# A change to a kernel

A Trainium2 kernel in Tile for eight cores. Each change is traced through the code before it is run; then its result is given, and at the end why.

## The inputs

From the reference program:

~~~python
kernel_name = 'mk_adaln_d1_jaxref_r8_c24b73'
~~~

The reference program's inputs, by name, type and shape, before any split over the cores:

~~~text
L0_attn_x: bfloat16 [4, 512, 256]
L0_attn_wq: bfloat16 [256, 256]
L0_attn_wk: bfloat16 [256, 256]
L0_attn_wv: bfloat16 [256, 256]
L0_attn_wo: bfloat16 [256, 256]
L0_ffn_gate_w: bfloat16 [32, 256]
L0_ffn_gate_up_proj: bfloat16 [32, 192, 256]
L0_ffn_down_proj: bfloat16 [32, 256, 96]
L0_ffn_shared_gate_w: bfloat16 [512, 256]
L0_ffn_shared_up_w: bfloat16 [512, 256]
L0_ffn_shared_down_w: bfloat16 [256, 512]
L0_ffn_shared_expert_gate_w: bfloat16 [1, 256]
L0_c: bfloat16 [4, 256]
L0_wmod: bfloat16 [256, 1536]
~~~

## The kernel

This version passes the check below.

~~~python
import concourse.bass as bass
import concourse.tile as tile
from concourse import mybir
from concourse.masks import make_identity
AF = mybir.ActivationFunctionType
ALU = mybir.AluOpType
AX = mybir.AxisListType
ET = mybir.EngineType
BF = mybir.dt.bfloat16
F32 = mybir.dt.float32
I32 = mybir.dt.int32
HEADROOM = 80.0
MAX_SPREAD = 148.0
FLAG_AT = 0.99
GROUPS = [list(range(8))]
def input_shard_spec():
    allc = ("core_a", "core_b", "hbm")
    return {
        "L0_attn_x": (("core_a", "core_b"), None, None),
        "L0_c": (("core_a", "core_b"), None),
        "L0_ffn_gate_up_proj": (allc, None, None),
        "L0_ffn_down_proj": (allc, None, None),
        "L0_ffn_shared_gate_w": (allc, None),
        "L0_ffn_shared_up_w": (allc, None),
        "L0_ffn_shared_down_w": (None, allc),
    }
def kernel(tc, ins, outs):
    nc = tc.nc
    x = ins["L0_attn_x"]
    wq, wk, wv, wo = (ins["L0_attn_w" + s] for s in "qkvo")
    gw = ins["L0_ffn_gate_w"]
    gu = ins["L0_ffn_gate_up_proj"]
    dn = ins["L0_ffn_down_proj"]
    sgw, suw, sdw = ins["L0_ffn_shared_gate_w"], ins["L0_ffn_shared_up_w"], ins["L0_ffn_shared_down_w"]
    segw = ins["L0_ffn_shared_expert_gate_w"]
    cin, wmod = ins["L0_c"], ins["L0_wmod"]
    out = outs[0]
    import contextlib
    with contextlib.ExitStack() as st:
        man = contextlib.ExitStack()
        man.enter_context(tc.manual_schedule(engines={ET.PE, ET.Activation, ET.DVE, ET.Pool}))
        cp = st.enter_context(tc.tile_pool(name="const", bufs=1))
        wp = st.enter_context(tc.tile_pool(name="work", bufs=2))
        pa = st.enter_context(tc.tile_pool(name="pacc", bufs=2, space=bass.MemoryType.PSUM))
        pt = st.enter_context(tc.tile_pool(name="ptp", bufs=2, space=bass.MemoryType.PSUM))
        pbig = contextlib.ExitStack()
        pb = pbig.enter_context(tc.tile_pool(name="pbig", bufs=2, space=bass.MemoryType.PSUM))
        def big(dt=F32):
            return pb.tile([128, 1024], dt, name="big", tag="big")
        def acc():
            return pa.tile([128, 512], F32, name="acc", tag="acc")
        def tp(shape, dt):
            return pt.tile(shape, dt, name="tp", tag="tp")
        x_sb = cp.tile([128, 4, 256], BF, name="x_sb")
        xv = x[0].rearrange("(t p) d -> p t d", p=128)
        nc.sync.dma_start(out=x_sb[:, 0:2], in_=xv[:, 0:2])
        nc.scalar.dma_start(out=x_sb[:, 2:4], in_=xv[:, 2:4])
        w_sb = {nm: cp.tile([128, 2, 256], BF, name="w_sb_" + nm) for nm in "kqvo"}
        def wload(eng, nm, w):
            eng.dma_start(out=w_sb[nm][:], in_=w.rearrange("(b p) i -> p b i", p=128))
        cT = cp.tile([128, 2], BF, name="cT")
        nc.scalar.dma_start(out=cT[:], in_=cin[0].rearrange("(k p) -> p k", p=128))
        wload(nc.sync, "k", wk)
        wload(nc.scalar, "q", wq)
        wm = cp.tile([128, 2, 1536], BF, name="wm")
        wmv = wmod.rearrange("(k p) j -> p k j", p=128)
        gu_sb = cp.tile([128, 6, 256], BF, name="gu_sb")
        nc.sync.dma_start(out=gu_sb[:], in_=gu.rearrange("e n d -> (e n) d").rearrange("(j p) d -> p j d", p=128))
        nc.sync.dma_start(out=wm[:, :, 0:512], in_=wmv[:, :, 0:512])
        nc.scalar.dma_start(out=wm[:, :, 512:1536], in_=wmv[:, :, 512:1536])
        wload(nc.sync, "v", wv)
        dn_sb = cp.tile([128, 4, 2, 96], BF, name="dn_sb")
        nc.sync.dma_start(out=dn_sb[:].rearrange("p e b f -> p (e b) f"),
                          in_=dn.rearrange("e n d -> (e n) d").rearrange("(j p) d -> p j d", p=128))
        sh_sb = cp.tile([128, 256], BF, name="sh_sb")
        nc.sync.dma_start(out=sh_sb[0:64], in_=sgw[:, :])
        nc.sync.dma_start(out=sh_sb[64:128], in_=suw[:, :])
        sd_sb = cp.tile([128, 2, 64], BF, name="sd_sb")
        nc.sync.dma_start(out=sd_sb[:], in_=sdw.rearrange("(b p) f -> p b f", p=128))
        gw_sb = cp.tile([33, 256], BF, name="gw_sb")
        nc.sync.dma_start(out=gw_sb[0:32], in_=gw[:, :])
        nc.sync.dma_start(out=gw_sb[32:33], in_=segw[:, :])
        wload(nc.sync, "o", wo)
        pid_sp = nc.sync.partition_id()
        own_sp = pid_sp % 2
        x_own = cp.tile([128, 2, 256], BF, name="x_own")
        nc.sync.dma_start(out=x_own[:], in_=x[0, bass.ds(own_sp * 256, 256), :].rearrange("(t p) d -> p t d", p=128))
        own_pe = nc.tensor.partition_id() % 2
        own_off = own_pe * 256
        wz = cp.tile([128, 512], BF, name="wz")
        ws = cp.tile([128, 1], F32, name="ws")
        wqT = cp.tile([128, 2, 16, 32], BF, name="wqT")
        wkT = cp.tile([128, 2, 16, 32], BF, name="wkT")
        identf = cp.tile([128, 128], F32, name="identf")
        ident = cp.tile([128, 128], BF, name="ident")
        mhalf = cp.tile([128, 4], F32, name="mhalf")
        ones16 = cp.tile([128, 1], F32, name="ones16")
        head = cp.tile([128, 1], F32, name="head")
        hmask = cp.tile([128, 4, 32], BF, name="hmask")
        bones = cp.tile([128, 80], F32, name="bones")
        bo4 = cp.tile([128, 4], F32, name="bo4")
        vaug = cp.tile([128, 4, 16, 17], BF, name="vaug")
        sel = cp.tile([33, 9, 128], BF, name="sel")
        modB = cp.tile([128, 6], F32, name="modB")
        gb = cp.tile([128, 256], F32, name="gb")
        gbr = cp.tile([128, 256], F32, name="gbr")
        gbm = cp.tile([128, 256], F32, name="gbm")
        gbn = cp.tile([128, 256], F32, name="gbn")
        screp = cp.tile([128, 2, 128], BF, name="screp")
        woT = cp.tile([128, 2, 256], BF, name="woT")
        gwf = cp.tile([33, 256], F32, name="gwf")
        gwT = cp.tile([128, 2, 33], F32, name="gwT")
        gs_sb = cp.tile([128, 4, 4, 128], BF, name="gs_sb")
        ds_sb = cp.tile([128, 4, 256], BF, name="ds_sb")
        mv = cp.tile([128, 4, 2], F32, name="mv")
        h_tok = cp.tile([128, 4, 256], BF, name="h_tok")
        rstd = cp.tile([128, 4], F32, name="rstd")
        vcp, acp, gcp = nc.vector.tensor_copy, nc.scalar.copy, nc.gpsimd.tensor_copy
        def warm(n, cols=512):
            p = pt.tile([128, 512], F32, name="tp", tag="tp")
            for _ in range(n):
                nc.tensor.matmul(p[:, 0:cols], wz[:, 0:128], wz[:, 0:cols], start=True, stop=True)
        nc.vector.memset(wz[:], 0.0)
        nc.scalar.activation(ws[:], wz[:, 0:1], AF.Tanh)
        make_identity(nc, identf[:])
        nc.gpsimd.memset(mhalf[:], -0.5)
        nc.gpsimd.memset(bones[:], 0.0)
        nc.gpsimd.memset(hmask[:], 0.0)
        warm(6)
        nc.vector.memset(wkT[:], 0.0)
        nc.vector.memset(wqT[:], 0.0)
        nc.vector.memset(sel[:], 0.0)
        bst = [cp.tile([128, 6], F32, name=f"bst{i}") for i in range(4)]
        def bn(i):
            nc.vector.bn_stats(bst[i][:], x_sb[:, i, :])
        def aggr(i):
            nc.vector.bn_aggr(mv[:, i, :], bst[i][:])
        def rs(i):
            nc.vector.tensor_scalar(rstd[:, i:i + 2], mv[:, i:i + 2, 1], 1e-5, None, op0=ALU.add)
            nc.gpsimd.tensor_tensor(rstd[:, i:i + 2], rstd[:, i:i + 2], mhalf[:, 0:2], op=ALU.pow)
        def norm(i):
            nc.vector.tensor_scalar(h_tok[:, i, :], x_sb[:, i, :], mv[:, i, 0:1], rstd[:, i:i + 1],
                                    op0=ALU.subtract, op1=ALU.mult)
        def wtr(nm):
            p = tp([128, 2, 256], BF)
            for k in range(2):
                for b in range(2):
                    nc.tensor.transpose(p[:, k, b * 128:(b + 1) * 128], w_sb[nm][:, b, k * 128:(k + 1) * 128], ident[:])
            return p
        def wev(p, dst, padded, engs):
            for k in range(2):
                if padded:
                    engs[k](dst[:, k, :, 0:16], p[:, k, :].rearrange("p (h d) -> p h d", d=16))
                else:
                    engs[k](dst[:, k, :], p[:, k, :])
        bn(0)
        bn(1)
        vcp(ident[:], identf[:])
        aggr(0)
        aggr(1)
        bn(2)
        rs(0)
        bn(3)
        aggr(2)
        hc = cp.tile([128, 2], F32, name="hc")
        nc.vector.tensor_scalar(hc[:], cT[:], 0.5, None, op0=ALU.mult)
        aggr(3)
        thc = cp.tile([128, 2], F32, name="thc")
        nc.scalar.activation(thc[:], cT[:], AF.Tanh, scale=0.5)
        sc = cp.tile([128, 2], BF, name="sc")
        nc.vector.scalar_tensor_tensor(sc[:], thc[:], 1.0, hc[:], op0=ALU.add, op1=ALU.mult)
        rs(2)
        wev(wtr("k"), wkT, True, (acp, acp))
        nc.vector.tensor_reduce(ones16[:], identf[:, 16:128:32], axis=AX.X, op=ALU.add)
        nc.vector.tensor_reduce(bo4[:], identf[:].rearrange("p (g r) -> p g r", g=4)[:, :, 0:16], axis=AX.X, op=ALU.add)
        wev(wtr("q"), wqT, True, (acp, acp))
        norm(0)
        norm(1)
        modA = cp.tile([128, 4], F32, name="modA")
        pmA = tp([128, 4], F32)
        for q in range(2):
            for b in range(2):
                for k in range(2):
                    nc.tensor.matmul(pmA[:, 2 * q + b:2 * q + b + 1], wm[:, k, q * 256 + b * 128:q * 256 + b * 128 + 128],
                                     sc[:, k:k + 1], start=k == 0, stop=k == 1)
        vcp(modA[:, 0:2], pmA[:, 0:2])
        nc.vector.tensor_scalar(modA[:, 2:4], pmA[:, 2:4], 1.0, None, op0=ALU.add)
        norm(2)
        norm(3)
        nc.vector.tensor_scalar(head[:], ones16[:], HEADROOM, None, op0=ALU.mult)
        vcp(hmask[:, :, 16], bo4[:])
        vcp(bones[:].rearrange("p (b r) -> p b r", r=20)[:, :, 0:4], bo4[:].unsqueeze(1).to_broadcast([128, 4, 4]))
        mine = cp.tile([128, 3, 2, 2, 128], BF, name="mine")
        mine_ds = cp.tile([128, 1280], BF, name="mine_ds")
        every = cp.tile([128, 8, 3 * 512], BF, name="every")
        every_ds = cp.tile([128, 8, 1280], BF, name="every_ds")
        every_d = every_ds[:, :, 0:768]
        every_s = every_ds[:, :, 768:1280]
        def gutr(k):
            p = pa.tile([128, 768], BF, name="acc", tag="acc")
            for j in range(6):
                nc.tensor.transpose(p[:, j * 128:(j + 1) * 128], gu_sb[:, j, k * 128:(k + 1) * 128], ident[:])
            return p[:].rearrange("p (e g f c) -> p g f e c", e=4, g=2, f=3)
        def guev(p, k, g, cpy):
            cpy(mine[:, :, g, k, :].rearrange("p f (e c) -> p f e c", e=4), p[:, g])
        def spread(f, dst, src):
            with tc.collective(replica_groups=GROUPS, shared_outs=[dst[:]], sems=1, stream="w%d" % f) as cc:
                (recv,) = cc.sems
                inc = cc.remote_dma_broadcast_einops(dst[:], src, remote_sem=recv, repeat="R p f -> S p R f")
                cc.wait_inc(recv, inc, acquire=[dst[:]])
        hT = cp.tile([128, 2, 512], BF, name="hT")
        hp = [pb.tile([128, 512], BF, name="big", tag="big") for _ in range(2)]
        def htr(i):
            for k in range(2):
                nc.tensor.transpose(hp[k][:, i * 128:(i + 1) * 128], h_tok[:, i, k * 128:(k + 1) * 128], ident[:])
        wvT = cp.tile([128, 2, 256], BF, name="wvT")
        dcp = cp.tile([128, 2, 3, 4, 32], BF, name="dcp")
        gp0 = gutr(0)
        htr(0)
        htr(1)
        guev(gp0, 0, 0, acp)
        guev(gp0, 0, 1, acp)
        htr(2)
        htr(3)
        nc.vector.tensor_scalar(hT[:, 0, :], hp[0][:], modA[:, 2:3], modA[:, 0:1], op0=ALU.mult, op1=ALU.add)
        nc.scalar.activation(hT[:, 1, :], hp[1][:], AF.Identity, scale=modA[:, 3:4], bias=modA[:, 1:2])
        hold = {}
        pmS = cp.tile([128, 6], F32, name="pmS")
        def mod_pe():
            misc = hold["misc"] = tp([128, 512], F32)
            for qi, q in enumerate((3, 4, 2)):
                for b in range(2):
                    for k in range(2):
                        nc.tensor.matmul(misc[:, 2 * qi + b:2 * qi + b + 1], wm[:, k, q * 256 + b * 128:q * 256 + b * 128 + 128],
                                         sc[:, k:k + 1], start=k == 0, stop=k == 1)
            for k in range(2):
                nc.tensor.transpose(misc[:, 16 + 33 * k:49 + 33 * k], gwf[:, k * 128:(k + 1) * 128], identf[0:33, 0:33])
            for k in range(2):
                nc.tensor.matmul(misc[:, 128:384], screp[:, k, :], wm[:, k, 1280:1536], start=k == 0, stop=k == 1)
        def mod_ev():
            misc = hold["misc"]
            vcp(pmS[:], misc[:, 0:6])
            vcp(gwT[:], misc[:, 16:82].rearrange("p (k c) -> p k c", k=2))
            vcp(gbr[:], misc[:, 128:384])
        def mod_dve():
            sg = cp.tile([128, 2], F32, name="sga")
            mg = cp.tile([128, 2], F32, name="mga")
            src = pmS[:, 4:6]
            nc.vector.tensor_scalar(sg[:], src, 0.0, 2.0, op0=ALU.is_ge, op1=ALU.mult)
            nc.vector.tensor_scalar(mg[:], src, 0.25, None, op0=ALU.max)
            vcp(modB[:, 0:2], pmS[:, 0:2])
            nc.vector.scalar_tensor_tensor(mg[:], src, -1.0, mg[:], op0=ALU.mult, op1=ALU.max)
            nc.vector.tensor_scalar(modB[:, 2:4], pmS[:, 2:4], 1.0, None, op0=ALU.add)
            nc.vector.scalar_tensor_tensor(modB[:, 4:6], sg[:], -1.0, mg[:], op0=ALU.add, op1=ALU.mult)
            for b in range(2):
                nc.vector.tensor_scalar(w_sb["o"][:, b, :], w_sb["o"][:, b, :], modB[:, 4 + b:5 + b], None, op0=ALU.mult)
        gp1 = gutr(1)
        pwv = wtr("v")
        guev(gp1, 1, 0, vcp)
        guev(gp1, 1, 1, vcp)
        wev(pwv, wvT, False, (vcp, vcp))
        nc.gpsimd.memset(vaug[:, :, :, 16:17], 1.0)
        spread(0, every, mine[:].rearrange("p f g k c -> p (f g k c)"))
        kT = cp.tile([128, 4, 512], BF, name="kT")
        qT = cp.tile([128, 4, 256], BF, name="qT")
        kab = cp.tile([128, 4], F32, name="kab")
        ksum = cp.tile([128, 4], F32, name="ksum")
        qab = cp.tile([128, 4, 256], BF, name="qab")
        ubd = cp.tile([128, 4, 128], BF, name="ubd")
        def kproj(b, p):
            for k in range(2):
                nc.tensor.matmul(p, wkT[:, k, 4 * b:4 * b + 4, :].rearrange("p h d -> p (h d)"), hT[:, k, :], start=k == 0, stop=k == 1)
        def kevac(b, p, on_act):
            if on_act:
                nc.scalar.activation(kT[:, b, :], p, AF.Identity, bias=ones16[:], accum_out=ksum[:, b:b + 1])
            else:
                nc.vector.tensor_scalar(kT[:, b, :], p, ones16[:], 0.0, op0=ALU.add, op1=ALU.add, accum_out=ksum[:, b:b + 1])
        def kmax_r(b):
            nc.vector.tensor_reduce(kab[:, b:b + 1], kT[:, b, :], axis=AX.X, op=ALU.max, apply_absolute_value=True)
        def kmax_u(b):
            nc.vector.tensor_scalar(ubd[:, b, :], hmask[:].rearrange("p g r -> p (g r)"), kab[:, b:b + 1], -1.0, op0=ALU.mult, op1=ALU.mult)
        def kmax(b):
            kmax_r(b)
            kmax_u(b)
        pq = {}
        def qproj(b, slot):
            for k in range(2):
                nc.tensor.matmul(pq[b], wqT[:, k, 4 * b:4 * b + 4, :].rearrange("p h d -> p (h d)"),
                                 hT[:, k, bass.ds(own_off, 256)], start=slot == 0 and k == 0, stop=k == 1, skip_group_check=True)
        def qabs(b, src, n=1):
            nc.scalar.activation(qab[:, b:b + n, :].rearrange("p b q -> p (b q)"), src, AF.Abs)
        def bound(b):
            nc.tensor.matmul(pq[b], ubd[:, b, :], qab[:, b, :], start=False, stop=True, skip_group_check=True)
        def vproj(i2):
            p = tp([128, 2, 256], F32) if i2 == 0 else pa.tile([128, 2, 256], F32, name="acc", tag="acc")
            for j in range(2):
                i = 2 * i2 + j
                for k in range(2):
                    nc.tensor.matmul(p[:, j, :], hT[:, k, i * 128:(i + 1) * 128], wvT[:, k, :], start=k == 0, stop=k == 1)
            return p
        def vevac(i2, p, cpy):
            cpy(vaug[:, 2 * i2:2 * i2 + 2, :, 0:16], p[:].rearrange("p t (h d) -> p t h d", d=16))
        units = [(t, b, gp) for t in range(2) for b in range(4) for gp in range(2)]
        sbuf = {}
        pv = {}
        def scores(u, s):
            t, b, gp = units[u]
            for kt in range(4):
                for j in range(2):
                    g = 2 * gp + j
                    nc.tensor.matmul(s[:, j * 512 + kt * 128:j * 512 + (kt + 1) * 128],
                                     kT[32 * g:32 * g + 32, b, kt * 128:(kt + 1) * 128],
                                     qT[32 * g:32 * g + 32, b, t * 128:(t + 1) * 128], start=True, stop=True)
        def weigh(u, s, pr):
            t, b, gp = units[u]
            nc.scalar.activation(pr[:].rearrange("p a k q -> p (a k q)"), s[:], AF.Exp)
        def values(u, pr):
            t, b, gp = units[u]
            for j in range(2):
                h = 4 * b + 2 * gp + j
                for kt in range(4):
                    nc.tensor.matmul(pv[t][:, h * 17:h * 17 + 17], pr[:, j, kt, :], vaug[:, kt, h, :], start=kt == 0, stop=kt == 3)
        prs = {}
        def expo(u):
            prs[u] = wp.tile([128, 2, 4, 128], BF, name="pr", bufs=10)
            weigh(u, sbuf[u], prs[u])
        def snext(u, busy=0):
            sbuf[u] = big()
            if busy:
                nc.tensor.matmul(sbuf[u][:, 0:busy], wz[:, 0:128], wz[:, 0:busy], start=True, stop=True)
            scores(u, sbuf[u])
        def dum(t):
            if t not in pv:
                pv[t] = acc()
            for _ in range(2):
                nc.tensor.matmul(pv[t][:, 272:512], wz[:, 0:128], wz[:, 0:240], start=True, stop=True)
        def val(u):
            if units[u][0] not in pv:
                pv[units[u][0]] = acc()
            values(u, prs[u])
        def unit(u):
            expo(u)
            if u + 2 < len(units):
                snext(u + 2)
            val(u)
        def qevac(b, on_act=False):
            if on_act:
                nc.scalar.activation(qT[:, b, :], pq[b], AF.Identity, bias=head[:])
            else:
                nc.vector.tensor_scalar(qT[:, b, :], pq[b], head[:], None, op0=ALU.add)
        bonesv = bones[:, 0:64].rearrange("p (b h) -> p b h", h=16)
        kbd = cp.tile([128, 4, 16], BF, name="kbd")
        kmean = cp.tile([128, 4], F32, name="kmean")
        nmx = cp.tile([16, 1], F32, name="nmx")
        bnd = cp.tile([1, 1], F32, name="bnd")
        flag = cp.tile([1, 1], I32, name="flag")
        def check_a(part):
            if part == 0:
                nc.vector.tensor_scalar(kmean[:], ksum[:], 0.0, None, op0=ALU.max)
                nc.vector.scalar_tensor_tensor(kmean[:], ksum[:], -1.0, kmean[:], op0=ALU.mult, op1=ALU.max)
            else:
                nc.vector.scalar_tensor_tensor(kmean[:], kmean[:], 1.0 / 512.0, kab[:], op0=ALU.mult, op1=ALU.add)
                nc.vector.scalar_tensor_tensor(kbd[:], bonesv, 1.0 / MAX_SPREAD, kmean[:].unsqueeze(2).to_broadcast([128, 4, 16]), op0=ALU.mult, op1=ALU.mult)
        def check_b():
            pc = hold["pc"] = tp([16, 256], F32)
            for b in range(4):
                nc.tensor.matmul(pc[:], kbd[:, b], qab[:, b, :], start=b == 0, stop=b == 3)
            nc.vector.tensor_reduce(nmx[:], pc[:], axis=AX.X, op=ALU.max)
        def check_c():
            px = hold["px"] = tp([1, 16], F32)
            nc.tensor.transpose(px[:], nmx[:], identf[0:16, 0:16])
            nc.vector.tensor_reduce(bnd[:], px[:], axis=AX.X, op=ALU.max)
            nc.vector.tensor_scalar(flag[:], bnd[:], FLAG_AT, None, op0=ALU.is_gt)
        def rest_a_pe():
            pd = hold["pd"] = tp([128, 768], BF)
            for f in range(3):
                for b in range(2):
                    nc.tensor.transpose(pd[:, f * 256 + b * 128:f * 256 + (b + 1) * 128], dcp[:, b, f].rearrange("p e c -> p (e c)"), ident[:])
        def rest_a_dve():
            vcp(mine_ds[:, 0:768], hold["pd"][:])
        def rest_b_pe():
            ps = hold["ps"] = tp([128, 512], BF)
            for k in range(2):
                nc.tensor.transpose(ps[:, k * 128:(k + 1) * 128], sh_sb[:, k * 128:(k + 1) * 128], ident[:])
            for b in range(2):
                for a in range(2):
                    nc.tensor.transpose(ps[64 * a:64 * a + 64, 256 + b * 128:256 + (b + 1) * 128], sd_sb[:, b, :], ident[:])
        def rest_b_dve():
            vcp(mine_ds[:, 768:1280], hold["ps"][:])
        def wo_pe():
            hold["wo"] = wtr("o")
        def wo_dve():
            wev(hold["wo"], woT, False, (vcp, vcp))
        def gate_b():
            nc.gpsimd.tensor_scalar(gbn[:], gbr[:], 0.0, 2.0, op0=ALU.is_ge, op1=ALU.mult)
            nc.gpsimd.tensor_scalar(gbn[:], gbn[:], -1.0, None, op0=ALU.add)
            nc.gpsimd.tensor_tensor(gbm[:], gbr[:], gbn[:], op=ALU.mult)
            nc.gpsimd.tensor_scalar(gbm[:], gbm[:], 0.25, None, op0=ALU.max)
            nc.gpsimd.tensor_tensor(gb[:], gbm[:], gbn[:], op=ALU.mult)
        for b in range(2):
            gcp(dcp[:, b], dn_sb[:, :, b, :].rearrange("p e (f c) -> p f e c", f=3))
        gcp(sel[0:32, 0:8].rearrange("p r (e f) -> p (r e) f", f=32), ident[0:32, 0:32].unsqueeze(2).to_broadcast([32, 32, 32]))
        nc.gpsimd.memset(sel[32:33, 8], 1.0)
        nc.gpsimd.tensor_copy(gwf[:], gw_sb[:])
        gcp(screp[:], sc[:].unsqueeze(2).to_broadcast([128, 2, 128]))
        def kp(b):
            pk = tp([128, 512], F32)
            kproj(b, pk[:])
            return pk
        pk0 = kp(0)
        q0 = acc()
        pq[0] = q0[:, 0:256]
        qproj(0, 0)
        pk1 = kp(1)
        q1 = acc()
        pq[1] = q1[:, 0:256]
        qproj(1, 0)
        kevac(0, pk0[:], True)
        qabs(0, pq[0])
        kmax(0)
        pk2 = kp(2)
        kevac(1, pk1[:], True)
        qabs(1, pq[1])
        bound(0)
        qevac(0)
        kmax(1)
        kevac(2, pk2[:], True)
        pv0_ = vproj(0)
        snext(0)
        snext(1)
        vevac(0, pv0_, acp)
        pk3 = kp(3)
        q2 = acc()
        pq[2], pq[3] = q2[:, 0:256], q2[:, 256:512]
        qproj(2, 0)
        qproj(3, 1)
        bound(1)
        kmax_r(2)
        qevac(1)
        kmax_u(2)
        expo(0)
        qabs(2, q2[:], 2)
        rest_a_pe()
        snext(2)
        kevac(3, pk3[:], False)
        bound(2)
        qevac(2)
        kmax_r(3)
        check_a(0)
        kmax_u(3)
        rest_a_dve()
        rest_b_pe()
        expo(1)
        snext(3)
        expo(2)
        snext(4, 512)
        bound(3)
        qevac(3)
        check_a(1)
        rest_b_dve()
        spread(1, every_ds, mine_ds[:])
        expo(3)
        snext(5, 512)
        check_b()
        expo(4)
        snext(6, 512)
        pv1_ = vproj(1)
        check_c()
        expo(5)
        snext(7)
        expo(6)
        nmz = cp.tile([128, 2, 4, 4, 32], BF, name="nmz")
        keep = cp.tile([128, 1], F32, name="keep")
        fl = nc.values_load(flag[0:1, 0:1], engines=[ET.PE, ET.DVE, ET.Activation], skip_runtime_bounds_check_because="0/1 from is_gt, only compared")
        with tc.If(fl > 0), nc.allow_low_precision(reason="the row max may be rounded to bf16"):
            nc.vector.memset(nmz[:], 0.0)
            nc.vector.tensor_scalar(keep[:], ones16[:], -1.0, 1.0, op0=ALU.mult, op1=ALU.add)
            for t in range(2):
                for b in range(4):
                    for g in range(4):
                        s = tp([128, 512], F32)
                        nc.tensor.matmul(s[:], qT[32 * g:32 * g + 16, b, t * 128:(t + 1) * 128], kT[32 * g:32 * g + 16, b, :], start=True, stop=True)
                        nc.vector.tensor_reduce(nmz[:, t, b, g, 16:17], s[:], axis=AX.X, op=ALU.max, negate=True)
            for t in range(2):
                for b in range(4):
                    s = tp([128, 128], BF)
                    nc.tensor.transpose(s[:], nmz[:, t, b].rearrange("p g r -> p (g r)"), ident[:])
                    nc.vector.scalar_tensor_tensor(qT[:, b, t * 128:(t + 1) * 128], qT[:, b, t * 128:(t + 1) * 128], keep[:], s[:],
                                                   op0=ALU.mult, op1=ALU.add)
            for u in range(7):
                scores(u, sbuf[6 + u % 2])
                weigh(u, sbuf[6 + u % 2], prs[u])
            scores(7, sbuf[7])
        def relayout(a):
            esv = every_s.rearrange("p (s a) f -> p a s f", a=2)
            gcp(gs_sb[:, :, :, 64 * a:64 * a + 64], esv[:, a, :, 0:256].rearrange("p s (c f) -> p s c f", f=64))
            gcp(ds_sb[64 * a:64 * a + 64], esv[64 * a:64 * a + 64, a, :, 256:512])
        x1 = [cp.tile([128, 256], F32, name=f"x1_{t}") for t in range(2)]
        state = [{}, {}]
        def wtile(t, shape, dt, nm):
            state[t][nm] = wp.tile(shape, dt, name=nm)
            return state[t][nm]
        def dve0(t):
            pvv = pv[t][:, 0:272].rearrange("p (h d) -> p h d", d=17)
            rz = wtile(t, [128, 16, 1], F32, "rz")
            nc.vector.reciprocal(rz[:], pvv[:, :, 16:17])
            at = wtile(t, [128, 16, 16], BF, "at")
            nc.vector.tensor_tensor(at[:], pvv[:, :, 0:16], rz[:].to_broadcast([128, 16, 16]), op=ALU.mult)
        def pe0(t):
            p = state[t]["p"] = tp([128, 2, 128], BF)
            for k in range(2):
                nc.tensor.transpose(p[:, k, :], state[t]["at"][:].rearrange("p h d -> p (h d)")[:, k * 128:(k + 1) * 128], ident[:])
        def dve1(t):
            vcp(wtile(t, [128, 2, 128], BF, "atT")[:], state[t]["p"][:])
        def pe1(t):
            p = state[t]["p"] = tp([128, 256], F32)
            for k in range(2):
                nc.tensor.matmul(p[:], state[t]["atT"][:, k, :], woT[:, k, :], start=k == 0, stop=k == 1)
        def dve2(t):
            nc.vector.tensor_tensor(x1[t][:], state[t]["p"][:], x_own[:, t, :], op=ALU.add)
            b6 = wtile(t, [128, 6], F32, "b6")
            mv2 = wtile(t, [128, 2], F32, "mv2")
            nc.vector.bn_stats(b6[:], x1[t][:])
            nc.vector.bn_aggr(mv2[:], b6[:])
            rs2 = wtile(t, [128, 1], F32, "rs2")
            nc.vector.tensor_scalar(rs2[:], mv2[:, 1:2], 1e-5, None, op0=ALU.add)
            nc.gpsimd.tensor_tensor(rs2[:], rs2[:], mhalf[:, 0:1], op=ALU.pow)
        def dve3(t):
            h2 = wtile(t, [128, 256], F32, "h2")
            nc.vector.tensor_scalar(h2[:], x1[t][:], state[t]["mv2"][:, 0:1], state[t]["rs2"][:], op0=ALU.subtract, op1=ALU.mult)
        def pe3(t):
            p = state[t]["p"] = tp([128, 2, 128], F32)
            for k in range(2):
                nc.tensor.transpose(p[:, k, :], state[t]["h2"][:, k * 128:(k + 1) * 128], identf[:])
        def dve4(t):
            p = state[t]["p"]
            h2T = wtile(t, [128, 2, 128], BF, "h2T")
            h2Tf = wtile(t, [128, 2, 128], F32, "h2Tf")
            for k in range(2):
                if t:
                    nc.scalar.activation(h2Tf[:, k, :], p[:, k, :], AF.Identity, scale=modB[:, 2 + k:3 + k], bias=modB[:, k:k + 1])
                else:
                    nc.vector.tensor_scalar(h2Tf[:, k, :], p[:, k, :], modB[:, 2 + k:3 + k], modB[:, k:k + 1], op0=ALU.mult, op1=ALU.add)
            (acp if t else vcp)(h2T[:], h2Tf[:])
        def pe4(t):
            pl = state[t]["p"] = tp([128, 33], F32)
            for k in range(2):
                nc.tensor.matmul(pl[:], state[t]["h2Tf"][:, k, :], gwT[:, k, :], start=k == 0, stop=k == 1)
        def dve5a(t):
            pl = state[t]["p"]
            m8 = wtile(t, [128, 8], F32, "m8")
            nc.vector.max(m8[:], pl[:, 0:32])
            nm = wtile(t, [128, 1], F32, "nm")
            nc.vector.tensor_scalar(nm[:], m8[:, 0:1], -0.5 if t else -1.0, None, op0=ALU.mult)
        def dve5b(t):
            pl, m8, nm = state[t]["p"], state[t]["m8"], state[t]["nm"]
            ex = wtile(t, [128, 32], F32, "ex")
            z = wtile(t, [128, 1], F32, "z")
            tg = wtile(t, [128, 1], F32, "tg")
            if t:
                nc.scalar.activation(ex[:], pl[:, 0:32], AF.Tanh, scale=0.5, bias=nm[:])
                dn1 = wtile(t, [128, 32], F32, "dn1")
                nc.vector.tensor_scalar(dn1[:], ex[:], -1.0, 1.0, op0=ALU.mult, op1=ALU.add)
                nc.vector.reciprocal(dn1[:], dn1[:])
                nc.vector.scalar_tensor_tensor(ex[:], ex[:], 1.0, dn1[:], op0=ALU.add, op1=ALU.mult, accum_out=z[:])
            else:
                nc.scalar.activation(ex[:], pl[:, 0:32], AF.Exp, bias=nm[:], accum_out=z[:])
            nc.scalar.activation(tg[:], pl[:, 32:33], AF.Tanh, scale=0.5)
            em = wtile(t, [128, 32], F32, "em")
            s4 = wtile(t, [128, 1], F32, "s4")
            nc.vector.scalar_tensor_tensor(em[:], pl[:, 0:32], m8[:, 3:4], ex[:], op0=ALU.is_ge, op1=ALU.mult, accum_out=s4[:])
            den = wtile(t, [128, 1], F32, "den")
            nc.vector.tensor_scalar(den[:], z[:], 1e-20, s4[:], op0=ALU.mult, op1=ALU.add)
            nc.vector.reciprocal(den[:], den[:])
            cb = wtile(t, [128, 33], BF, "cb")
            nc.vector.tensor_scalar(cb[:, 32:33], tg[:], 1.0, 0.5, op0=ALU.add, op1=ALU.mult)
            nc.vector.tensor_scalar(cb[:, 0:32], em[:], den[:], None, op0=ALU.mult)
        def pe5(t):
            p = state[t]["p"] = tp([33, 128], BF)
            nc.tensor.transpose(p[:], state[t]["cb"][:], ident[:])
        def dve6(t):
            vcp(wtile(t, [33, 128], BF, "cbT")[:], state[t]["p"][:])
        def w_pe(t, c):
            if "wt" not in state[t]:
                wtile(t, [128, 9, 128], BF, "wt")
            r0, n = 4 * c, (4, 4, 1)[c]
            p = state[t]["wp", c] = tp([128, n, 128], F32)
            for r in range(n):
                nc.tensor.matmul(p[:, r, :], sel[:, r0 + r, :], state[t]["cbT"][:], start=True, stop=True)
        def w_ev(t, c):
            r0, n = 4 * c, (4, 4, 1)[c]
            acp(state[t]["wt"][:, r0:r0 + n, :], state[t]["wp", c][:])
        gus, hhs = {}, {}
        y = {}
        def gate_up(t, gi):
            f, half = gi // 2, gi % 2
            h2T = state[t]["h2T"]
            gus[t, gi] = [pm.tile([128, 512], F32, name="gu", tag="gu") for _ in range(2)]
            for g in range(2):
                s = gus[t, gi][g]
                for r4 in range(4):
                    for k in range(2):
                        if gi < 6:
                            lw = every[:, half * 4 + r4, f * 512 + (2 * g + k) * 128:f * 512 + (2 * g + k + 1) * 128]
                        else:
                            lw = gs_sb[:, r4, 2 * k + g, :]
                        nc.tensor.matmul(s[:, r4 * 128:(r4 + 1) * 128], lw, h2T[:, k, :], start=k == 0, stop=k == 1)
        aas, bbs = {}, {}
        def silu(t, gi):
            aas[t, gi] = wp.tile([128, 512], BF, name="aa", bufs=3)
            nc.scalar.activation(aas[t, gi][:], gus[t, gi][0][:], AF.Silu)
        def glu_b(t, gi):
            bbs[t, gi] = wp.tile([128, 512], BF, name="bb", bufs=3)
            nc.vector.tensor_tensor(bbs[t, gi][:], aas[t, gi][:], gus[t, gi][1][:], op=ALU.mult)
        def glu_h(t, gi):
            half = gi % 2
            wt = state[t]["wt"]
            hh = wp.tile([128, 4, 128], BF, name="hh", bufs=3)
            wsl = wt[:, half * 4:half * 4 + 4, :] if gi < 6 else wt[:, 8:9, :].to_broadcast([128, 4, 128])
            nc.vector.tensor_tensor(hh[:], bbs[t, gi][:].rearrange("p (r q) -> p r q", r=4), wsl, op=ALU.mult)
            hhs[t, gi] = hh
        def down(t, gi):
            f, half = gi // 2, gi % 2
            if t not in y:
                y[t] = acc()
            for r4 in range(4):
                rw = every_d[:, half * 4 + r4, f * 256:(f + 1) * 256] if gi < 6 else ds_sb[:, r4, :]
                nc.tensor.matmul(y[t][:, 0:256], hhs[t, gi][:, r4, :], rw, start=(gi == 0 and r4 == 0), stop=(gi == 6 and r4 == 3))
        def finish(t):
            yo = wp.tile([128, 256], F32, name="yo")
            nc.vector.tensor_tensor(yo[:], y[t][:, 0:256], gb[:], op=ALU.mult)
            om = cp.tile([128, 256], BF, name=f"om{t}")
            nc.vector.tensor_tensor(om[:], yo[:], x1[t][:], op=ALU.add)
            oe = cp.tile([128, 8, 256], BF, name=f"oe{t}")
            with tc.collective(replica_groups=GROUPS, shared_outs=[oe[:]], sems=1, stream="o%d" % t) as cc:
                (recv,) = cc.sems
                inc = cc.remote_dma_broadcast_einops(oe[:], om[:], remote_sem=recv, repeat="R p f -> S p R f")
                cc.wait_inc(recv, inc, acquire=[oe[:]])
            nc.sync.dma_start(out=out.rearrange("b s d -> (b s) d").rearrange("(r a p) d -> a p r d", r=8, a=2, p=128)[t], in_=oe[:])
        def run(t, *fs):
            for f in fs:
                f(t)
        vevac(1, pv1_, vcp)
        snext(8, 512)
        mod_pe()
        mod_ev()
        mod_dve()
        expo(7)
        snext(9)
        val(0)
        val(1)
        val(2)
        expo(8)
        snext(10, 256)
        val(3)
        val(4)
        val(5)
        expo(9)
        snext(11, 256)
        val(6)
        val(7)
        dve0(0)
        wo_pe()
        wo_dve()
        val(8)
        expo(10)
        snext(12)
        dum(1)
        run(0, pe0, dve1)
        val(9)
        expo(11)
        snext(13)
        dum(1)
        run(0, pe1, dve2, dve3)
        gate_b()
        val(10)
        val(11)
        expo(12)
        snext(14)
        dum(1)
        val(12)
        expo(13)
        snext(15)
        dum(1)
        run(0, pe3, dve4)
        val(13)
        expo(14)
        dum(1)
        val(14)
        run(0, pe4, dve5a)
        expo(15)
        pbig.close()
        pm = st.enter_context(tc.tile_pool(name="pmoe", bufs=4, space=bass.MemoryType.PSUM, reuse_waits="tile"))
        gate_up(0, 0)
        dve5b(0)
        val(15)
        gate_up(0, 1)
        run(0, pe5, dve6)
        silu(0, 0)
        dve0(1)
        relayout(0)
        w_pe(0, 0)
        w_pe(0, 1)
        w_ev(0, 0)
        silu(0, 1)
        w_ev(0, 1)
        glu_b(0, 0)
        run(1, pe0, dve1)
        w_pe(0, 2)
        w_ev(0, 2)
        glu_h(0, 0)
        G = [(t, g) for t in range(2) for g in range(7)]
        chain = {0: (pe1, dve2), 1: (dve3, pe3, dve4), 2: (pe4, dve5a), 3: (dve5b,), 4: (pe5, dve6),
                 5: (lambda t: w_pe(t, 0), lambda t: w_ev(t, 0), lambda t: w_pe(t, 1), lambda t: w_ev(t, 1)),
                 6: (lambda t: w_pe(t, 2), lambda t: w_ev(t, 2))}
        for i, (t, g) in enumerate(G):
            if i + 2 < len(G):
                gate_up(*G[i + 2])
                silu(*G[i + 2])
            if i + 1 < len(G):
                glu_b(*G[i + 1])
                if i != 6:
                    glu_h(*G[i + 1])
            down(t, g)
            run(1, *chain.get(i, ()))
            if i == 6:
                glu_h(*G[i + 1])
            if i == 1:
                relayout(1)
            if g == 6:
                finish(t)
        man.close()
~~~

## The check

Each version is built for the chip and then run in the instruction-level simulator with its race detector on. The run must end, and the outputs must be finite and agree with the reference within bounds. A version can fail by a data race, a semaphore race, a deadlock, NaN or inf, wrong values, a read of memory that it has not written, or a refusal by the build. The simulator fills memory that was never written with NaN and refuses most reads of bytes that still belong to an earlier tile. Tile gives a tile its slot at its first write; tiles of one tag take their slots in the order in which the code first writes them, while other ready work may be reordered; a deadlock over slots is found when the kernel is built.

## Change 1, to the kernel above

~~~diff
--- before.py
+++ after.py
@@ -227,7 +227,7 @@
         hold = {}
         pmS = cp.tile([128, 6], F32, name="pmS")
         def mod_pe():
-            misc = hold["misc"] = tp([128, 512], F32)
+            misc = hold["misc"] = acc()
             for qi, q in enumerate((3, 4, 2)):
                 for b in range(2):
                     for k in range(2):
@@ -292,7 +292,7 @@
         def bound(b):
             nc.tensor.matmul(pq[b], ubd[:, b, :], qab[:, b, :], start=False, stop=True, skip_group_check=True)
         def vproj(i2):
-            p = tp([128, 2, 256], F32) if i2 == 0 else pa.tile([128, 2, 256], F32, name="acc", tag="acc")
+            p = tp([128, 2, 256], F32)
             for j in range(2):
                 i = 2 * i2 + j
                 for k in range(2):
@@ -362,7 +362,7 @@
                 nc.vector.scalar_tensor_tensor(kmean[:], kmean[:], 1.0 / 512.0, kab[:], op0=ALU.mult, op1=ALU.add)
                 nc.vector.scalar_tensor_tensor(kbd[:], bonesv, 1.0 / MAX_SPREAD, kmean[:].unsqueeze(2).to_broadcast([128, 4, 16]), op0=ALU.mult, op1=ALU.mult)
         def check_b():
-            pc = hold["pc"] = tp([16, 256], F32)
+            pc = hold["pc"] = pa.tile([16, 256], F32, name="acc", tag="acc")
             for b in range(4):
                 nc.tensor.matmul(pc[:], kbd[:, b], qab[:, b, :], start=b == 0, stop=b == 3)
             nc.vector.tensor_reduce(nmx[:], pc[:], axis=AX.X, op=ALU.max)
@@ -429,12 +429,12 @@
         snext(0)
         snext(1)
         vevac(0, pv0_, acp)
-        pk3 = kp(3)
         q2 = acc()
         pq[2], pq[3] = q2[:, 0:256], q2[:, 256:512]
         qproj(2, 0)
         qproj(3, 1)
         bound(1)
+        pk3 = kp(3)
         kmax_r(2)
         qevac(1)
         kmax_u(2)
@@ -445,27 +445,28 @@
         kevac(3, pk3[:], False)
         bound(2)
         qevac(2)
+        mod_pe()
         kmax_r(3)
         check_a(0)
         kmax_u(3)
-        rest_a_dve()
         rest_b_pe()
         expo(1)
         snext(3)
         expo(2)
-        snext(4, 512)
+        snext(4)
         bound(3)
         qevac(3)
         check_a(1)
+        rest_a_dve()
         rest_b_dve()
         spread(1, every_ds, mine_ds[:])
         expo(3)
-        snext(5, 512)
+        snext(5)
         check_b()
         expo(4)
-        snext(6, 512)
+        snext(6)
+        check_c()
         pv1_ = vproj(1)
-        check_c()
         expo(5)
         snext(7)
         expo(6)
@@ -478,14 +479,14 @@
             for t in range(2):
                 for b in range(4):
                     for g in range(4):
-                        s = tp([128, 512], F32)
-                        nc.tensor.matmul(s[:], qT[32 * g:32 * g + 16, b, t * 128:(t + 1) * 128], kT[32 * g:32 * g + 16, b, :], start=True, stop=True)
-                        nc.vector.tensor_reduce(nmz[:, t, b, g, 16:17], s[:], axis=AX.X, op=ALU.max, negate=True)
+                        s = sbuf[6 + g // 2][:, 512 * (g % 2):512 * (g % 2) + 512]
+                        nc.tensor.matmul(s, qT[32 * g:32 * g + 16, b, t * 128:(t + 1) * 128], kT[32 * g:32 * g + 16, b, :], start=True, stop=True)
+                        nc.vector.tensor_reduce(nmz[:, t, b, g, 16:17], s, axis=AX.X, op=ALU.max, negate=True)
             for t in range(2):
                 for b in range(4):
-                    s = tp([128, 128], BF)
-                    nc.tensor.transpose(s[:], nmz[:, t, b].rearrange("p g r -> p (g r)"), ident[:])
-                    nc.vector.scalar_tensor_tensor(qT[:, b, t * 128:(t + 1) * 128], qT[:, b, t * 128:(t + 1) * 128], keep[:], s[:],
+                    s = sbuf[6 + b % 2][:, 0:128]
+                    nc.tensor.matmul(s, nmz[:, t, b].rearrange("p g r -> p (g r)"), ident[:], start=True, stop=True)
+                    nc.vector.scalar_tensor_tensor(qT[:, b, t * 128:(t + 1) * 128], qT[:, b, t * 128:(t + 1) * 128], keep[:], s,
                                                    op0=ALU.mult, op1=ALU.add)
             for u in range(7):
                 scores(u, sbuf[6 + u % 2])
@@ -641,51 +642,49 @@
             for f in fs:
                 f(t)
         vevac(1, pv1_, vcp)
-        snext(8, 512)
-        mod_pe()
         mod_ev()
         mod_dve()
+        snext(8)
         expo(7)
-        snext(9)
         val(0)
         val(1)
         val(2)
+        snext(9)
         expo(8)
-        snext(10, 256)
         val(3)
         val(4)
         val(5)
+        snext(10)
         expo(9)
-        snext(11, 256)
         val(6)
         val(7)
         dve0(0)
         wo_pe()
         wo_dve()
+        snext(11)
+        expo(10)
         val(8)
-        expo(10)
+        run(0, pe0, dve1)
         snext(12)
-        dum(1)
-        run(0, pe0, dve1)
+        expo(11)
         val(9)
-        expo(11)
-        snext(13)
         dum(1)
         run(0, pe1, dve2, dve3)
         gate_b()
+        snext(13)
+        expo(12)
+        dum(1)
         val(10)
         val(11)
-        expo(12)
         snext(14)
+        expo(13)
         dum(1)
         val(12)
-        expo(13)
         snext(15)
+        expo(14)
+        run(0, pe3, dve4)
         dum(1)
-        run(0, pe3, dve4)
         val(13)
-        expo(14)
-        dum(1)
         val(14)
         run(0, pe4, dve5a)
         expo(15)
~~~

### Trace

1. The hunks in order.
- `mod_pe`: `misc` moves from tag `tp` to tag `acc`, still [128,512] F32, one bank.
- `vproj`: both calls now use `tp`.
- `check_b`: `pc` moves to `acc`, [16,256] F32.
- `kp(3)` moves after `bound(1)`.
- `mod_pe()` moves up to follow `qevac(2)`; `rest_a_dve()` moves down after `check_a(1)`; busy counts leave `snext(4..6)`; `check_c` now precedes `vproj(1)`.
- The `tc.If` body uses `sbuf[6]` and `sbuf[7]` instead of new `tp` tiles, and a matmul by `ident` instead of a transpose.
- The tail reorders `snext`, `expo`, `val`, `dum` and the `run` calls.

2. The `acc` tag has two slots, so a tile waits until one of them is free. The new first-write order is gp0, gp1, q0, q1, q2, misc, pc, pv0, pv1, y0, y1.
- q2 needs q0 free. Its users `qabs(0, pq[0])`, `bound(0)` and `qevac(0)` all come earlier.
- misc needs q1 free. Does `bound(1)` or `qevac(1)` come later than `mod_pe()`? Both are written before `expo(0)`, and `qabs(1, pq[1])` earlier still.
- pc needs q2 free. Its last users are `bound(3)` and `qevac(3)`, and both precede `check_b()`.
- pv0 needs pc free. `check_b()`, whose `tensor_reduce` reads it last, precedes `val(0)`.
- pv1 first appears in `val(8)`, and misc was read by `mod_ev()` before.
- y0 follows `dve0(0)`, and y1 follows `dve0(1)`.
Every wait points backward in program order.

3. The `tp` tag, also two slots, now runs pmA, wv, pk0, pk1, pk2, pv0_, pk3, pd, ps, px, pv1_, wo, pe0, pe1, pe3, pe4.
- pk3 needs pk2 released: `kevac(2, pk2[:], True)` precedes it.
- pd needs pv0_: `vevac(0, pv0_, acp)` precedes it.
- ps needs pk3: `kevac(3, pk3[:], False)` precedes `rest_b_pe()`.
- px needs pd. `rest_a_dve()` was moved later; is it still ahead of `check_c()`? It sits after `check_a(1)`, and `check_c()` comes after `expo(4)`, so it is.
- pv1_ needs ps: `rest_b_dve()` precedes it. With the old order, pv1_ before px, these pairs would differ; the swap of `check_c` matches the new tag.
- wo needs px, read inside `check_c`. pe0 needs pv1_, read by `vevac(1, pv1_, vcp)`. pe1 needs wo, read in `wo_dve`.
No forward edge appears on this tag either.

4. Does the earlier `mod_pe` read anything not yet written? It reads `wm`, `sc`, `gwf`, `screp` and `identf`. `gwf` is written by `nc.gpsimd.tensor_copy(gwf[:], gw_sb[:])` and `screp` by `gcp(screp[:], ...)`, both before `kp(0)`. The Pool work in front of them needs `dn_sb`, `ident` and earlier items, none produced after `mod_pe`. `mod_ev` reads columns 0:6, 16:82 and 128:384: exactly 3·2 columns, 2·33 columns from 16, and 256 from 128. All are written.

5. Do the has_written bits survive the moves? `bound(1)` uses `start=False` into q1, whose bank was opened by `qproj(1, 0)`. misc, which would clear that bank, comes only after `bound(1)`. For q2, `qproj(2, 0)` clears the bank and `qproj(3, 1)` finds clear bits in columns 256:512 and overwrites; `kp(3)` now comes after that and writes a `tp` bank. In `pc`, the four matmuls are one group. `dum(1)` clears the bits of pv1's bank, but each head group of four `kt` matmuls inside `values` is consecutive on PE, so no open group is cut. The Trainium skill's PSUM page says a `first_mm` clears bits and not data, so finished heads stay.

6. The `big` slots: `snext(u+2)` needs `expo(u)`. `snext(2)` follows `expo(0)`; `snext(8)` follows `expo(6)`; `snext(9)` now follows `expo(7)` and `val(0..2)`; `snext(15)` follows `expo(13)`. Each `expo(u)` still follows its `snext(u)`: 11 then `expo(11)`, and 14, 15 likewise. Removing the busy matmul leaves no column unwritten, because `scores` writes 2·4·128 = 1024 columns with `start=True`.

7. `pr` has ten slots. `expo(10)` needs `val(0)` done and `expo(15)` needs `val(5)`; both are far ahead. `val(8)` moving behind `expo(10)` changes nothing in that count.

8. The If body. `sbuf[6 + g // 2][:, 512*(g%2):...]` gives sbuf6 bank 0, sbuf6 bank 1, sbuf7 bank 0, sbuf7 bank 1 for g = 0..3. `sbuf[7]` holds unread scores of unit 7; are they lost? The body ends with `scores(7, sbuf[7])`, after `qT` was rewritten, so `expo(7)` reads fresh values. `sbuf[6]` was read by `expo(6)` before. Their slots are not reused until `snext(8)` and `snext(9)`, both after the If.

9. Row tiles: the PSUM page warns that two TensorE writes from different row tiles into one bank collide. `scores(7)` wrote sbuf7 bank 0 from rows 64..95 (g=2) and bank 1 from rows 96..127 (g=3). The first writes in the If put g=2 and g=3 in those same banks. Later rounds of each g reuse its bank after a DVE read. The ident matmuls write bank 0 of sbuf6 and sbuf7, with DVE reads before and after. The collision does not arise.

10. Legality: `nc.tensor.matmul(s, nmz..., ident[:])` gives nmz transposed, two BF operands, F32 output of 128 columns in one bank. The DVE operation has `s` as its only PSUM tensor input; `qT` is in SBUF. Legal, and the value of each entry is exact.

11. Tail dependencies: `run(0, pe0, dve1)` needs `at` from `dve0(0)`, which follows `val(7)`. `pe1` needs `woT` from `wo_dve()`. `dve4` needs `modB` from `mod_dve()`. `wo_pe()` follows the scaling of `w_sb["o"]` in `mod_dve`. `spread(1...)` still follows `rest_a_dve` and `rest_b_dve`, so all 1280 columns are written.

12. Weighing: no place leads to a failure. The riskiest new access is the overwrite of `sbuf[7]` in the If, closed by `scores(7, sbuf[7])`; next is misc kept over the If, closed by `mod_ev()` ahead of `val(0)`. The forecast is a pass.

Verdict before the run: it passes the check (chance of passing: 90 in 100).

### Result

The version passed the check.

## Why change 1 passed

A near version deadlocked:

~~~text
concourse.bass_interp.DeadlockException: Deadlock detected!
Tile tp_523 (needed by I-520, BassTileConditionalBlock from kernel.py::476) is waiting for a slot of tag 'tp' (without tag= or offset=, a tile's tag is its name) of pool 'ptp' (bufs=2); only 1 of that tag's slots is held (by tp_495), but this control-flow block can't start until as many are free as its body uses.
If the tiles on a line above must be live at the same time, raise bufs= for their tag or give some of them another tag.
Core 0, ins I-716, InstTensorCopy from kernel.py::302 deadlocked waiting for instruction I-520, BassTileConditionalBlock from kernel.py::476 to start in instruction I-716
[cut]
~~~

From that version to this one:

~~~diff
--- before.py
+++ after.py
@@ -480,12 +480,12 @@
                 for b in range(4):
                     for g in range(4):
-                        s = tp([128, 512], F32)
-                        nc.tensor.matmul(s[:], qT[32 * g:32 * g + 16, b, t * 128:(t + 1) * 128], kT[32 * g:32 * g + 16, b, :], start=True, stop=True)
-                        nc.vector.tensor_reduce(nmz[:, t, b, g, 16:17], s[:], axis=AX.X, op=ALU.max, negate=True)
+                        s = sbuf[6 + g // 2][:, 512 * (g % 2):512 * (g % 2) + 512]
+                        nc.tensor.matmul(s, qT[32 * g:32 * g + 16, b, t * 128:(t + 1) * 128], kT[32 * g:32 * g + 16, b, :], start=True, stop=True)
+                        nc.vector.tensor_reduce(nmz[:, t, b, g, 16:17], s, axis=AX.X, op=ALU.max, negate=True)
             for t in range(2):
                 for b in range(4):
-                    s = tp([128, 128], BF)
-                    nc.tensor.transpose(s[:], nmz[:, t, b].rearrange("p g r -> p (g r)"), ident[:])
-                    nc.vector.scalar_tensor_tensor(qT[:, b, t * 128:(t + 1) * 128], qT[:, b, t * 128:(t + 1) * 128], keep[:], s[:],
+                    s = sbuf[6 + b % 2][:, 0:128]
+                    nc.tensor.matmul(s, nmz[:, t, b].rearrange("p g r -> p (g r)"), ident[:], start=True, stop=True)
+                    nc.vector.scalar_tensor_tensor(qT[:, b, t * 128:(t + 1) * 128], qT[:, b, t * 128:(t + 1) * 128], keep[:], s,
                                                    op0=ALU.mult, op1=ALU.add)
             for u in range(7):
~~~

The change most easily breaks at the `tc.If`. Before that block `pv1_ = vproj(1)` is written, and its reader `vevac(1, pv1_, vcp)` stands after the block, so one of the two `tp` slots stays held across it. The message states the rule: a control-flow block "can't start until as many are free as its body uses".

The near version's body made its own tiles, `s = tp([128, 512], F32)` and `s = tp([128, 128], BF)`. Its message shows a body tile, tp_523, lacking a slot while tp_495 holds one. The copy I-716 waits for the block to start, and the block waits for a slot. I-716 is the evacuation of `pv1_`: line 302 is the `cpy(vaug...)` line of `vevac`, and of its two calls only `vevac(1, pv1_, vcp)` stands after the block. So tp_495 is `pv1_`, the only `tp` tile written before the block and read after it.

The lines `s = sbuf[6 + g // 2][:, 512 * (g % 2):512 * (g % 2) + 512]` and `s = sbuf[6 + b % 2][:, 0:128]` make the body allocate no PSUM tile. The scores they overwrite are remade: `scores(7, sbuf[7])` ends the body.

In the kernel before the change the body did allocate from `tp`, but there `vproj(1)` took an `acc` slot and `mod_pe()` stood after the block; `px`, the last `tp` tile before it, was read inside `check_c()`.

On a chip. No chip run of this version is shown, and a pass in the simulator leaves that open.

The trace in hindsight. The forecast was right, but the deciding risk was never tested: slots needed by the block as a unit. Step 3 follows `tp` through px, pv1_ and wo and omits that `pv1_` is held across the block, which is what the near version's body tiles ran into. Step 8 closes the data side of the same lines correctly: `scores(7, sbuf[7])` restores what is overwritten.

The order in step 2 holds: `val(8)` stands after `dve0(0)` and before the first `dum(1)`, so the order of `acc` is as listed. Step 3's list leaves out the `tp` tiles before pmA and after pe4, whose order the change leaves as it was. No recounted number fails. Step 9 rests on the code alone: the result shows neither that the body of the `tc.If` ran nor that the simulator checks row-tile collisions.

To carry over. When a change keeps a pool tile live across a `tc.If`, count the slots of that tag the body itself allocates against those left free when the block starts, not only the first-write order.
